# Re-plan of the slot schedule for the interleaved retention and MoE work, with the A-bank assignment and the state-update order revised to match

A Trainium2 kernel in raw Bass, reviewed for correctness before it was run.

## The reference

~~~python
import numpy as np
import jax
import jax.numpy as jnp
def _softmax(x, axis=-1):
    return jax.nn.softmax(x, axis=axis)
def _gelu(x):
    return jax.nn.gelu(x, approximate=True)
def _silu(x):
    return jax.nn.silu(x)
def _sigmoid(x):
    return jax.nn.sigmoid(x)
def _layernorm(x, axis=-1, eps=1e-05):
    m = jnp.mean(x, axis=axis, keepdims=True)
    v = jnp.var(x, axis=axis, keepdims=True)
    return (x - m) / jnp.sqrt(v + eps)
def _scatter_add(tgt, idx, src, axis=0):
    return tgt.at[idx].add(src)
def _segment_sum(src, seg, n):
    return jax.ops.segment_sum(src, seg, n)
kernel_name = 'mk_seq_postln_d1_jaxref_r4_cda07f'
def setup_inputs(seed: int=0):
    np.random.seed(seed)
    _w = jnp.asarray
    def _L0_attn_setup():
        import jax, jax.numpy as jnp
        import numpy as np
        EMBED_DIM = 256
        VALUE_DIM = 512
        NUM_HEADS = 8
        KEY_DIM = EMBED_DIM // NUM_HEADS
        HEAD_DIM = VALUE_DIM // NUM_HEADS
        EPS = 1e-05
        B, S = (2, 512)
        def _xavier(k, shape, gain):
            a = gain * np.sqrt(6.0 / (shape[0] + shape[1]))
            return jax.random.uniform(k, shape, jnp.float32, -a, a)
        def _rel_pos(slen):
            lin = jnp.linspace(0.0, 1.0, KEY_DIM // 2)
            angle = jnp.repeat(1.0 / 10000.0 ** lin, 2)
            decay = jnp.log1p(-2.0 ** (-5.0 - jnp.arange(NUM_HEADS, dtype=jnp.float32)))
            idx = jnp.arange(slen, dtype=jnp.float32)
            sin = jnp.sin(idx[:, None] * angle[None, :])
            cos = jnp.cos(idx[:, None] * angle[None, :])
            diff = idx[:, None] - idx[None, :]
            m = jnp.where(diff[None] >= 0, jnp.exp(diff[None] * decay[:, None, None]), 0.0)
            m = m / jnp.sqrt(m.sum(-1, keepdims=True))
            return (sin, cos, m)
        def _rotate_every_two(x):
            x1 = x[..., ::2]
            x2 = x[..., 1::2]
            return jnp.stack((-x2, x1), axis=-1).reshape(x.shape)
        key = jax.random.key(seed)
        ks = jax.random.split(key, 6)
        g = 2.0 ** (-2.5)
        return {'x': jax.random.normal(ks[0], (B, S, EMBED_DIM), jnp.float32), 'wq': _xavier(ks[1], (EMBED_DIM, EMBED_DIM), g), 'wk': _xavier(ks[2], (EMBED_DIM, EMBED_DIM), g), 'wv': _xavier(ks[3], (EMBED_DIM, VALUE_DIM), g), 'wg': _xavier(ks[4], (EMBED_DIM, VALUE_DIM), g), 'wo': _xavier(ks[5], (VALUE_DIM, EMBED_DIM), 1.0)}
    _L0_attn_in = _L0_attn_setup()
    def _L0_ffn_setup():
        import jax, jax.numpy as jnp
        import numpy as np
        BEST_K = 2
        def _expert(xf, w1, w3, w2):
            return jax.nn.silu(xf @ w1) * (xf @ w3) @ w2
        key = jax.random.key(seed)
        ks = jax.random.split(key, 9)
        E, S_sh, D, H = (8, 2, 256, 128)
        B, S = (2, 512)
        w = lambda k, shape: jax.random.normal(k, shape, dtype=jnp.float32) * 0.02
        return {'x': jax.random.normal(ks[0], (B, S, D), dtype=jnp.float32), 'router_w': w(ks[1], (D, E)), 'router_b': jnp.zeros((E,), dtype=jnp.float32), 'routed_w1': w(ks[2], (E, D, H)), 'routed_w3': w(ks[3], (E, D, H)), 'routed_w2': w(ks[4], (E, H, D)), 'shared_w1': w(ks[5], (S_sh, D, H)), 'shared_w3': w(ks[6], (S_sh, D, H)), 'shared_w2': w(ks[7], (S_sh, H, D))}
    _L0_ffn_in = _L0_ffn_setup()
    _d = {'L0_attn_x': _L0_attn_in['x'], 'L0_attn_wq': _L0_attn_in['wq'], 'L0_attn_wk': _L0_attn_in['wk'], 'L0_attn_wv': _L0_attn_in['wv'], 'L0_attn_wg': _L0_attn_in['wg'], 'L0_attn_wo': _L0_attn_in['wo'], 'L0_ffn_router_w': _L0_ffn_in['router_w'], 'L0_ffn_router_b': _L0_ffn_in['router_b'], 'L0_ffn_routed_w1': _L0_ffn_in['routed_w1'], 'L0_ffn_routed_w3': _L0_ffn_in['routed_w3'], 'L0_ffn_routed_w2': _L0_ffn_in['routed_w2'], 'L0_ffn_shared_w1': _L0_ffn_in['shared_w1'], 'L0_ffn_shared_w3': _L0_ffn_in['shared_w3'], 'L0_ffn_shared_w2': _L0_ffn_in['shared_w2']}
    _x0 = _d['L0_attn_x']
    _d['L0_attn_x'] = jax.random.normal(jax.random.fold_in(jax.random.key(seed), 1), (8, 1024, 256), dtype=_x0.dtype)
    del _x0
    return _d
def reference(L0_attn_x, L0_attn_wq, L0_attn_wk, L0_attn_wv, L0_attn_wg, L0_attn_wo, L0_ffn_router_w, L0_ffn_router_b, L0_ffn_routed_w1, L0_ffn_routed_w3, L0_ffn_routed_w2, L0_ffn_shared_w1, L0_ffn_shared_w3, L0_ffn_shared_w2):
    def _L0_attn_ref(x, wq, wk, wv, wg, wo):
        import jax, jax.numpy as jnp
        import numpy as np
        EMBED_DIM = 256
        VALUE_DIM = 512
        NUM_HEADS = 8
        KEY_DIM = EMBED_DIM // NUM_HEADS
        HEAD_DIM = VALUE_DIM // NUM_HEADS
        EPS = 1e-05
        B, S = (2, 512)
        def _xavier(k, shape, gain):
            a = gain * np.sqrt(6.0 / (shape[0] + shape[1]))
            return jax.random.uniform(k, shape, jnp.float32, -a, a)
        def _rel_pos(slen):
            lin = jnp.linspace(0.0, 1.0, KEY_DIM // 2)
            angle = jnp.repeat(1.0 / 10000.0 ** lin, 2)
            decay = jnp.log1p(-2.0 ** (-5.0 - jnp.arange(NUM_HEADS, dtype=jnp.float32)))
            idx = jnp.arange(slen, dtype=jnp.float32)
            sin = jnp.sin(idx[:, None] * angle[None, :])
            cos = jnp.cos(idx[:, None] * angle[None, :])
            diff = idx[:, None] - idx[None, :]
            m = jnp.where(diff[None] >= 0, jnp.exp(diff[None] * decay[:, None, None]), 0.0)
            m = m / jnp.sqrt(m.sum(-1, keepdims=True))
            return (sin, cos, m)
        def _rotate_every_two(x):
            x1 = x[..., ::2]
            x2 = x[..., 1::2]
            return jnp.stack((-x2, x1), axis=-1).reshape(x.shape)
        b, s, _ = x.shape
        sin, cos, mask = _rel_pos(s)
        q = x @ wq
        k = x @ wk * KEY_DIM ** (-0.5)
        v = x @ wv
        g = x @ wg
        q = q.reshape(b, s, NUM_HEADS, KEY_DIM).transpose(0, 2, 1, 3)
        k = k.reshape(b, s, NUM_HEADS, KEY_DIM).transpose(0, 2, 1, 3)
        qr = q * cos + _rotate_every_two(q) * sin
        kr = k * cos + _rotate_every_two(k) * sin
        vr = v.reshape(b, s, NUM_HEADS, HEAD_DIM).transpose(0, 2, 1, 3)
        qk = jnp.einsum('bhik,bhjk->bhij', qr, kr) * mask[None]
        denom = jnp.clip(jnp.abs(jax.lax.stop_gradient(qk).sum(-1, keepdims=True)), 1.0, None)
        qk = qk / denom
        out = jnp.einsum('bhij,bhjd->bihd', qk, vr)
        out = out * jax.lax.rsqrt(jnp.mean(out * out, axis=-1, keepdims=True) + EPS)
        out = out.reshape(b, s, VALUE_DIM)
        out = jax.nn.silu(g) * out
        return out @ wo
    def _L0_ffn_ref(x, router_w, router_b, routed_w1, routed_w3, routed_w2, shared_w1, shared_w3, shared_w2):
        import jax, jax.numpy as jnp
        import numpy as np
        BEST_K = 2
        def _expert(xf, w1, w3, w2):
            return jax.nn.silu(xf @ w1) * (xf @ w3) @ w2
        B, S, D = x.shape
        T = B * S
        xf = x.reshape(T, D)
        logits = xf @ router_w + router_b
        topk_vals, topk_idx = jax.lax.top_k(logits, BEST_K)
        sparse = jnp.full_like(logits, -jnp.inf)
        sparse = sparse.at[jnp.arange(T)[:, None], topk_idx].set(topk_vals)
        gates = jax.nn.softmax(sparse, axis=-1)
        routed = jax.vmap(_expert, in_axes=(None, 0, 0, 0))(xf, routed_w1, routed_w3, routed_w2)
        routed_out = jnp.einsum('etd,te->td', routed, gates)
        shared_out = jax.vmap(_expert, in_axes=(None, 0, 0, 0))(xf, shared_w1, shared_w3, shared_w2).sum(axis=0)
        return (routed_out + shared_out).reshape(B, S, D)
    x = L0_attn_x
    x = _layernorm(x + _L0_attn_ref(x, L0_attn_wq, L0_attn_wk, L0_attn_wv, L0_attn_wg, L0_attn_wo), axis=-1)
    x = _layernorm(x + _L0_ffn_ref(x, L0_ffn_router_w, L0_ffn_router_b, L0_ffn_routed_w1, L0_ffn_routed_w3, L0_ffn_routed_w2, L0_ffn_shared_w1, L0_ffn_shared_w3, L0_ffn_shared_w2), axis=-1)
    return x
_drawn_inputs = setup_inputs
def setup_inputs(seed=0):
    import zlib
    import numpy as np
    out = dict(_drawn_inputs(seed))
    spreads = {'L0_ffn_router_b': (0.0, 0.8)}
    factors = {'L0_ffn_router_w': 7.813,
     'L0_ffn_routed_w1': 6.756,
     'L0_ffn_routed_w3': 6.674,
     'L0_ffn_routed_w2': 6.676,
     'L0_ffn_shared_w1': 3.405,
     'L0_ffn_shared_w3': 3.36,
     'L0_ffn_shared_w2': 3.363}
    for name, (base, spread) in spreads.items():
        noise = np.random.default_rng([zlib.crc32(name.encode()), seed]).standard_normal(out[name].shape)
        drawn = base * np.exp(spread * noise) if base else spread * noise
        out[name] = jnp.asarray(drawn.astype(out[name].dtype))
    for name, factor in factors.items():
        out[name] = (out[name] * factor).astype(out[name].dtype)
    return out
~~~

## The kernel before

This version passed the check below.

Parts that the change does not touch are left out, as marked.

~~~python
import math
from contextlib import ExitStack
import numpy as np
import concourse.bass as bass
from concourse import mybir
BATCH, SEQ, D = 8, 1024, 256
HEADS, KD, HD = 8, 32, 64
VD = HEADS * HD
EXPERTS, SHARED, HID = 8, 2, 128
EPS = 1e-5
P = 128
TPG = 4
GPB = SEQ // (P * TPG)
CHUNKS = SEQ // P
NG = BATCH * GPB
GT = TPG * P
KC = D // P
VC = VD // P
HG = HEADS // 4
HE = HD + 1
OW = 4 * HE
NE = SHARED + EXPERTS
EW = KC * HID * 2 + D
PROJ = 3
PAD = 3.0e38
CONST_WIDTHS = [("gamma", 2 * HEADS), ("cos", CHUNKS * KD), ("sin", CHUNKS * KD), ("causal", P),
                ("block", HG * OW), ("gamma_chunk", HG), ("rowsum", CHUNKS * HEADS), ("ident", P)]
CONST_AT, _at = {}, 0
for _name, _width in CONST_WIDTHS:
    CONST_AT[_name] = (_at, _at + _width)
    _at += _width
CONSTS = _at
LATE = ("NORM", "YT", "WO", "X1", "X1T", "LOGITS")
SLOT = """NORM QK V YT G F WO QKT F X1 F X1T F LOGITS SCORES F F OUT F""".split()
SLOT_FIRST = """NORM QK V YT G F WO QKT F X1 X1T F LOGITS F SCORES F F OUT F""".split()
SLOTS = [SLOT_FIRST, SLOT, SLOT, SLOT]
AHEAD = ("YT",)
def feed_forward_steps(g):
    before = g.before(1)
    steps = [("H3", NE - 1, before), ("W", NE - 2, before), ("W", NE - 1, before)] if before.exists() else []
    steps += [(part, i, g) for part, i in (("H1", 0), ("H3", 0), ("H1", 1), ("H3", 1), ("H1", 2), ("W", 1), ("H3", 2))]
    for i in range(3, NE):
        steps += [("H1", i, g), ("H3", i, g), ("W", i - 1, g)]
    return steps[:-2]
def schedule(ga, gf):
    steps = feed_forward_steps(gf) if gf else []
    out = []
    for t in range(TPG) if ga else ():
        for n, part in enumerate(SLOTS[t]):
            if part == "F":
                own = all(p in ("F", "OUT") for p in SLOTS[t][n:]) and t == TPG - 1
                take = len(steps) if own and "F" not in SLOTS[t][n + 1:] else min(1, len(steps))
                if t == 0 and steps and steps[0][2] is gf and "X1T" in SLOTS[t][n:]:
                    take = 0
                out += [steps.pop(0) for _ in range(take)]
            elif part in LATE:
                if t:
                    out.append((part, t - 1, ga))
                elif gf:
                    out.append((part, TPG - 1, gf))
            else:
                out.append((part, t, ga))
                if part == "OUT" and t == 0 and gf and gf.before(1).exists():
                    out.append(("RESULT", 0, gf.before(1)))
    if not ga:
        out = [(part, TPG - 1, gf) for part in LATE] + steps[:3] + [("RESULT", 0, gf.before(1))] + steps[3:]
        out += [("H3", NE - 1, gf), ("W", NE - 2, gf), ("W", NE - 1, gf), ("RESULT", 0, gf)]
    return out
def sums_in_halves(parts):
    out = []
    for n, (part, i, g) in enumerate(parts):
        if part == "W":
            out.append(("SUM1", i, g))
            if n + 1 == len(parts) or parts[n + 1][0] not in AHEAD:
                out.append(("SUM2", i, g))
        else:
            out.append((part, i, g))
            if n and parts[n - 1][0] == "W" and part in AHEAD:
                out.append(("SUM2",) + parts[n - 1][1:])
    return out
class Group:
    def __init__(self, b, at):
        self.b, self.at = b, at
        self.p = at % GPB
    def tiles(self, t, per=1):
        return self.b * (per * CHUNKS) + per * (TPG * self.at + t + 1)
    def experts(self, i, per=1):
        return self.b * (per * NE * GPB) + per * (NE * self.at + i + 1)
    def down(self, i):
        return self.experts(max(i, -1) or 1, 2)
    def groups(self, per=1, k=1):
        return self.b * (per * GPB) + per * (self.at + k)
    def rows(self, per):
        return self.b * per + per * (self.at // GPB + 1)
    def states(self, chunk, per=1, updates=CHUNKS - 1):
        return self.b * (per * updates) + per * (self.at // GPB * updates + chunk)
    def index(self):
        return self.b * GPB + self.at
    def first(self):
        return isinstance(self.b, int) and self.index() == 0
    def exists(self):
        return not isinstance(self.b, int) or self.index() >= 0
    def before(self, k):
        return Group(self.b, self.at - k)
def positive(value):
    return not isinstance(value, int) or value > 0
def retention_moe_kernel(nc, x, xT, w_att, w_wo, w_ffn, w_router, b_router, consts, out):
    f32, f32r = mybir.dt.float32, mybir.dt.float32r
    ALU, ACT, AX = mybir.AluOpType, mybir.ActivationFunctionType, mybir.AxisListType
    x_v = x.rearrange("(g t p) d -> g p t d", t=TPG, p=P)
    out_v = out.rearrange("(g t p) d -> g p t d", t=TPG, p=P)
    with ExitStack() as ctx:
        def sb(name, shape, dt=f32):
            return ctx.enter_context(nc.sbuf_tensor(name, shape, dt))
        def sem(name):
            return ctx.enter_context(nc.semaphore(name))
# ... lines 117 to 167 left out
        A = ctx.enter_context(nc.psum_tensor("A", [P, 4, 512], f32))
        F = ctx.enter_context(nc.psum_tensor("F", [P, 4, 512], f32))
# ... lines 170 to 202 left out
        FIRST_PARTS = PROJ + 1
# ... lines 204 to 218 left out
        def _(sp):
            def load_xT(g):
                if not g.first():
                    sp.wait_ge(x_low, g.before(1).tiles(TPG - 1))
                sp.dma_start(xraw[:, :, :], xT[g.index()]).then_inc(s_xT, 16)
            def load_x(g):
                if positive(g.groups(1, -1)):
                    sp.wait_ge(ln_step, g.before(2).tiles(TPG - 1, 3))
                sp.dma_start(xres[:, g.p, :, :], x_v[g.index()]).then_inc(s_x[g.p], 16)
            def store(g):
                sp.wait_ge(result_sb, g.groups(TPG))
                sp.dma_start(out_v[g.index()], x1[:, g.p, :, :]).then_inc(s_out, 16)
            for n, (src, width, _, _) in enumerate(parts):
                if n == 1:
                    load_xT(Group(0, 0))
                    sp.dma_start(cst[:, :], consts).then_inc(s_cst, 16)
                if n == FIRST_PARTS:
                    load_x(Group(0, 0))
                    sp.dma_start(wr[:, :, :], w_router).then_inc(s_router, 16)
                    sp.dma_start(br[:, :], b_router).then_inc(s_router, 16)
                if n == len(parts) - 1:
                    load_xT(Group(0, 1))
                if n >= 2:
                    sp.wait_ge(w_low, n - 1)
                sp.dma_start(stage[n % 2][:, 0:width], src).then_inc(s_stage[n % 2], 16)
            sp.wait_ge(w_low, len(parts))
            load_x(Group(0, 1))
            load_xT(Group(0, 2))
# ... lines 247 to 257 left out
        def _(pe):
            def split_product(o, pairs):
                for k, (lhsT, rhs) in enumerate(pairs):
                    last = pe.matmul(o, lhsT, rhs, start=(k == 0), stop=(k == len(pairs) - 1))
                return last
            def project(g, t, j, bank, done):
                q = t % 2
                pairs = [(a[:, q, k, :], w[:, j, k, :]) for a, w in ((x_h, watt_h), (x_h, watt_l), (x_l, watt_h))
                         for k in range(KC)]
                split_product(A[:, bank, :], pairs).then_inc(done, 1)
            def group(ga, gf):
                for part, t, g in schedule(ga, gf):
                    c = TPG * g.p + t
                    if part == "QK":
                        pe.wait_ge(x_low, g.tiles(t))
                        if g.first() and t == 0:
                            pe.wait_ge(w_low, 1)
                        if positive(g.states(c, HG)):
                            pe.wait_ge(state_sb, g.states(c, HG))
                        project(g, t, 0, 0, qk_proj)
                    elif part == "V":
                        if g.first() and t == 0:
                            pe.wait_ge(w_low, 2)
                        project(g, t, 1, 1, v_proj)
                    elif part == "X1T":
                        pe.wait_ge(x1_sb, g.tiles(t))
                        for k in range(KC):
                            last = pe.transpose(A[:, 2, k * P:(k + 1) * P], x1[:, g.p, t, k * P:(k + 1) * P], ident)
                        last.then_inc(x1T_ps, 1)
                    elif part == "G":
                        if g.first() and t == 0:
                            pe.wait_ge(w_low, 3)
                        if positive(g.tiles(t - 1)):
                            pe.wait_ge(gated_sb, g.tiles(t - 1, HG))
                        project(g, t, 2, 2, g_proj)
                    elif part == "LOGITS":
                        pe.wait_ge(x1T_sb, g.tiles(t))
                        if g.first() and t == 0:
                            pe.wait_ge(s_router, 32)
                        if ga:
                            pe.wait_ge(qk_scaled, g.tiles(t + 1))
                        for k in range(KC):
                            last = pe.matmul(A[:, 0, 0:EXPERTS], x1T[:, k, :], wr[:, k, :],
                                             start=(k == 0), stop=(k == KC - 1))
                        last.then_inc(logits_ps, 1)
                    elif part == "QKT":
                        pe.wait_ge(qk_rot, g.tiles(t))
                        for k in range(4):
                            last = pe.transpose(A[:, 3, k * P:(k + 1) * P], qk[:, t % 2, k * P:(k + 1) * P], ident)
                        last.then_inc(qkT_ps, 1)
                    elif part == "SCORES":
                        pe.wait_ge(qkT_sb, g.tiles(t))
                        if positive(g.tiles(t - 1)):
                            pe.wait_ge(logits_sb, g.tiles(t - 1))
                            pe.wait_ge(x1T_low, g.tiles(t - 1))
                        pe.wait_ge(v_sb, g.tiles(t))
                        for h in range(HEADS):
                            r, m = h % 4, h // 4
                            last = pe.matmul(A[:, r, m * P:(m + 1) * P], qkT[r * KD:(r + 1) * KD, HG + m, :],
                                             qkT[r * KD:(r + 1) * KD, m, :], start=True, stop=True,
                                             tile_position=(r * KD, 0))
                        last.then_inc(scores_ps, 1)
                    elif part == "OUT":
                        pe.wait_ge(scores_sb, g.tiles(t, 2))
                        if c:
                            pe.wait_ge(state_sb, g.states(c, HG))
                        for m in range(HG):
                            if c:
                                pe.matmul(A[:, 2 + m, 0:OW], qkT[:, m, :], state[:, m, :], start=True, stop=False,
                                          skip_group_check=True)
                            for r in range(4):
                                last = pe.matmul(A[:, 2 + m, r * HE:(r + 1) * HE], scores[:, r, m, :],
                                                 v[:, 4 * m + r, :], start=(c == 0 and r == 0), stop=(r == 3),
                                                 skip_group_check=True)
                        last.then_inc(out_ps, 1)
                        if c < CHUNKS - 1:
                            for m in range(HG):
                                last = pe.matmul(A[:, m, 0:OW], qk[:, t % 2, (HG + m) * P:(HG + m + 1) * P],
                                                 v[:, 4 * m:4 * m + 4, :].rearrange("p h e -> p (h e)"),
                                                 start=True, stop=True)
                            last.then_inc(state_ps, 1)
                    elif part == "YT":
                        pe.wait_ge(y_sb, g.tiles(t))
                        for k in range(VC):
                            last = pe.transpose(A[:, 3, k * P:(k + 1) * P], y[:, k * P:(k + 1) * P], ident)
                        last.then_inc(yT_ps, 1)
                    elif part == "WO":
                        pe.wait_ge(yT_high, g.tiles(t))
                        if ga:
                            pe.wait_ge(gate_sb, g.tiles(t + 1))
                        if g.first() and t == 0:
                            pe.wait_ge(w_low, FIRST_PARTS)
                        o = A[:, 2, 0:D]
                        for w in (wo_h, wo_l):
                            for k in range(VC):
                                pe.matmul(o, yT_h[:, k, :], w[:, k, :], start=(w is wo_h and k == 0), stop=False)
                        pe.wait_ge(yT_low, g.tiles(t))
                        for k in range(VC):
                            last = pe.matmul(o, yT_l[:, k, :], wo_h[:, k, :], start=False, stop=(k == VC - 1))
                        last.then_inc(wo_ps, 1)
                    elif part in ("H1", "H3"):
                        i, w = t, (w1 if part == "H1" else w3)
                        if part == "H1":
                            if i == 0:
                                pe.wait_ge(x1T_low, g.tiles(TPG - 1))
                                if g.first():
                                    pe.wait_ge(w_low, len(parts))
                            if positive(g.experts(i - 1)):
                                pe.wait_ge(act1_sb, g.experts(i - 1))
                        else:
                            if positive(g.experts(i - 1)):
                                pe.wait_ge(hid_sb, g.experts(i - 1))
                        pairs = [(w(wf, i, k), a[:, g.p, k, :]) for wf, a in ((wf_h, x1_h), (wf_l, x1_h), (wf_h, x1_l))
                                 for k in range(KC)]
                        split_product(F[:, 0 if part == "H1" else 1, :], pairs).then_inc(
                            h1_ps if part == "H1" else h3_ps, 1)
                    elif part == "W":
                        i = t
                        pe.wait_ge(hid_low, g.experts(i))
                        if positive(g.experts(i - (2 if i == 1 else 1), 4)):
                            pe.wait_ge(sum_sb, g.experts(i - (2 if i == 1 else 1), 4))
                        for s in range(TPG):
                            cut = slice(s * P, (s + 1) * P)
                            pairs = [(a[:, e % 2, cut], w2(w, e)) for e in ((0, 1) if i == 1 else (i,))
                                     for a, w in ((hid_h, wf_h), (hid_h, wf_l), (hid_l, wf_h))]
                            last = split_product(F[:, 2 + s // 2, (s % 2) * D:(s % 2 + 1) * D], pairs)
                            if s % 2:
                                last.then_inc(ffn_ps, 2 if i == 1 else 1)
            pe.wait_ge(s_cst, 16)
            whole_run(pe, group)
        @block.scalar
        def _(act):
            def split_x(g, t):
                if t == 0:
                    act.wait_ge(s_xT, g.groups(16))
                if positive(g.tiles(t - 2)):
                    act.wait_ge(g_proj, g.tiles(t - 2))
                act.activation(x_h[:, t % 2, :, :], xraw[:, :, t * P:(t + 1) * P], ACT.Copy).then_inc(x_high, 1)
            def next_x(g, t):
                if t < TPG - 1:
                    split_x(g, t + 1)
                else:
                    split_x(Group(g.b, g.at + 1), 0)
            def weight(n):
                _, width, high, _ = parts[n]
                act.wait_ge(s_stage[n % 2], 16 * (n // 2 + 1))
                act.activation(high, stage[n % 2][:, 0:width], ACT.Copy).then_inc(w_high, 1)
            def group(ga, gf):
                for part, t, g in schedule(ga, gf):
                    if part == "V":
                        act.wait_ge(v_proj, g.tiles(t))
                        act.activation(v[:, :, 0:HD], A[:, 1, :].rearrange("p (h e) -> p h e", h=HEADS),
                                       ACT.Copy).then_inc(v_sb, 1)
                    elif part == "X1T":
                        act.wait_ge(x1T_ps, g.tiles(t))
                        src = A[:, 2, 0:D].rearrange("p (k n) -> p k n", k=KC)
                        act.activation(x1T[:, :, :], src, ACT.Copy).then_inc(x1T_sb, 1)
                        if t == 0 and positive(g.before(2).experts(NE - 1)):
                            act.wait_ge(h3_ps, g.before(2).experts(NE - 1))
                        act.activation(x1_h[:, g.p, :, t * P:(t + 1) * P], src, ACT.Copy).then_inc(x1T_high, 1)
                    elif part == "G":
                        act.wait_ge(g_proj, g.tiles(t))
                        if positive(g.tiles(t - 1)):
                            act.wait_ge(gated_sb, g.tiles(t - 1, HG))
                        act.activation(gate[:, :], A[:, 2, :], ACT.Silu).then_inc(gate_sb, 1)
                    elif part == "LOGITS" and t == TPG - 1:
                        act.wait_ge(offset_sb, g.groups())
                        act.activation(share[:, :, :], offset[:, :, :], ACT.Tanh).then_inc(share_sb, 1)
                    elif part == "QKT":
                        act.wait_ge(qkT_ps, g.tiles(t))
                        if positive(g.tiles(t - 1)):
                            act.wait_ge(out_ps, g.tiles(t - 1))
                        act.activation(qkT[:, :, :], A[:, 3, :].rearrange("p (k n) -> p k n", k=4),
                                       ACT.Copy).then_inc(qkT_sb, 1)
                        next_x(g, t)
                    elif part == "OUT":
                        act.wait_ge(out_ps, g.tiles(t))
                        if positive(g.tiles(t - 1)):
                            act.wait_ge(meansq_sb, g.tiles(t - 1))
                        act.activation(squares[:, :, :].rearrange("p (m r) e -> p m (r e)", m=HG), A[:, 2:4, 0:OW],
                                       ACT.Square, scale=float(HD) ** -0.5).then_inc(sq_sb, 1)
                        if gf is None:
                            for n in range(FIRST_PARTS + 3 * t, min(FIRST_PARTS + 3 * t + 3, len(parts))):
                                weight(n)
                    elif part == "YT":
                        act.wait_ge(yT_ps, g.tiles(t))
                        act.activation(yT_h[:, :, :], A[:, 3, :].rearrange("p (k n) -> p k n", k=VC),
                                       ACT.Copy).then_inc(yT_high, 1)
                    elif part == "H1":
                        act.wait_ge(h1_ps, g.experts(t))
                        if positive(g.experts(t - 1)):
                            act.wait_ge(hid_sb, g.experts(t - 1))
                        act.activation(act1[:, :], F[:, 0, :], ACT.Silu).then_inc(act1_sb, 1)
                    elif part == "H3":
                        act.wait_ge(hid_sb, g.experts(t))
                        if positive(g.down(t - 2)):
                            act.wait_ge(ffn_ps, g.down(t - 2))
                        act.activation(hid_h[:, t % 2, :], hid[:, t % 2, :], ACT.Copy).then_inc(hid_high, 1)
# ... lines 456 to 461 left out
        def _(pool):
            def split_x(g, t):
                pool.wait_ge(x_high, g.tiles(t))
                if positive(g.tiles(t - 2)):
                    pool.wait_ge(g_proj, g.tiles(t - 2))
                pool.tensor_tensor(x_l[:, t % 2, :, :], xraw[:, :, t * P:(t + 1) * P],
                                   x_h[:, t % 2, :, :].bitcast(f32), ALU.subtract).then_inc(x_low, 1)
            def next_x(g, t):
                if t < TPG - 1:
                    split_x(g, t + 1)
                else:
                    split_x(Group(g.b, g.at + 1), 0)
            def group(ga, gf):
                for part, t, g in schedule(ga, gf):
                    c = TPG * g.p + t
                    if part == "QK":
# ... lines 478 to 483 left out
                        for lo, hi in ((0, half), (half, KD)):
                            s = sin[:, c:c + 1, lo:hi].to_broadcast([P, 2 * HEADS, half])
                            pool.tensor_tensor(dst[:, :, lo:hi], src[:, :, half - lo:KD - lo], s,
                                               ALU.mult).then_inc(qk_sin, 1)
                    elif part == "QKT":
                        next_x(g, t)
# ... lines 490 to 518 left out
        def _(dve):
# ... lines 520 to 523 left out
            def group(ga, gf):
                for part, t, g in sums_in_halves(schedule(ga, gf)):
                    c = TPG * g.p + t
                    if part == "QK":
                        dve.wait_ge(qk_proj, g.tiles(t))
                        if positive(g.tiles(t - 1)):
                            dve.wait_ge(qk_sin, g.tiles(t - 1, 2))
                        heads = lambda a: a.rearrange("p (h k) -> p h k", k=KD)
                        dve.tensor_tensor(heads(qk_s[:, :]), heads(A[:, 0, :]),
                                          gamma.unsqueeze(2).to_broadcast([P, 2 * HEADS, KD]),
                                          ALU.mult).then_inc(qk_scaled, 1)
                        dve.wait_ge(qk_scaled, g.tiles(t))
                        dve.tensor_tensor(heads(qk_c[:, :]), heads(qk_s[:, :]),
                                          cos[:, c:c + 1, :].to_broadcast([P, 2 * HEADS, KD]),
                                          ALU.mult).then_inc(qk_cos, 1)
                    elif part == "G":
                        dve.wait_ge(qk_cos, g.tiles(t))
                        dve.wait_ge(qk_sin, g.tiles(t, 2))
                        dve.tensor_tensor(qk[:, t % 2, :], qk_c[:, :], qk_w[:, :], ALU.add).then_inc(qk_rot, 1)
                    elif part == "X1T":
                        dve.wait_ge(x1T_high, g.tiles(t))
                        cut = slice(t * P, (t + 1) * P)
                        dve.tensor_tensor(x1_l[:, g.p, :, cut], A[:, 2, 0:D].rearrange("p (k n) -> p k n", k=KC),
                                          x1_h[:, g.p, :, cut].bitcast(f32), ALU.subtract).then_inc(x1T_low, 1)
                    elif part == "LOGITS":
                        dve.wait_ge(logits_ps, g.tiles(t))
                        dve.tensor_tensor(logits[:, t, 0:EXPERTS], A[:, 0, 0:EXPERTS], br[:, :],
                                          ALU.add).then_inc(logits_sb, 1)
                        if t == TPG - 1:
                            route(g)
                    elif part == "SCORES":
                        dve.wait_ge(scores_ps, g.tiles(t))
                        for m in range(2):
                            dve.tensor_tensor(
                                scores[:, 2 * m:2 * m + 2, :, :].rearrange("p b m n -> p (b m) n"),
                                A[:, 2 * m:2 * m + 2, 0:2 * P].rearrange("p b (m n) -> p b m n", m=2),
                                causal.unsqueeze(1).to_broadcast([P, 4, P]), ALU.mult).then_inc(scores_sb, 1)
                    elif part == "OUT":
                        retention_out(g, t, c)
                        if gf is None:
                            for n in range(FIRST_PARTS + 3 * t, min(FIRST_PARTS + 3 * t + 3, len(parts))):
                                weight(n)
                    elif part == "NORM":
                        retention_norm(g, t)
                    elif part == "YT":
                        dve.wait_ge(yT_high, g.tiles(t))
                        dve.tensor_tensor(yT_l[:, :, :], A[:, 3, :].rearrange("p (k n) -> p k n", k=VC),
                                          yT_h[:, :, :].bitcast(f32), ALU.subtract).then_inc(yT_low, 1)
                    elif part == "WO":
                        layer_norm(g, t)
                    elif part == "X1":
                        layer_norm_apply(g, t)
                    elif part == "H3":
                        dve.wait_ge(act1_sb, g.experts(t))
                        dve.wait_ge(h3_ps, g.experts(t))
                        if positive(g.experts(max(t - 2, -1))):
                            dve.wait_ge(hid_low, g.experts(max(t - 2, -1)))
                        dve.tensor_tensor(hid[:, t % 2, :], F[:, 1, :], act1[:, :], ALU.mult).then_inc(hid_sb, 1)
                    elif part in ("SUM1", "SUM2"):
                        add_expert(g, t, 0 if part == "SUM1" else 1)
                        if (part, t) == ("SUM2", NE - 1):
                            moments_out(g)
                    elif part == "RESULT":
                        layer_norm_out(g)
            def hold():
                dve.sem_inc(held, 1)
            def retention_out(g, t, c):
                four = lambda a: a.rearrange("p (r e) -> p r e", e=HE)
                dve.wait_ge(sq_sb, g.tiles(t))
                dve.tensor_reduce(sumsq[:, :], squares[:, :, 0:HD], AX.X, ALU.add).then_inc(norm_step, 1)
                dve.tensor_tensor(denom[:, :], squares[:, :, HD], rowsum[:, c, :], ALU.max).then_inc(norm_step, 1)
                dve.wait_ge(norm_step, g.tiles(t, 2))
                dve.scalar_tensor_tensor(meansq[:, :], denom[:, :], HD * EPS, sumsq[:, :], ALU.mult,
                                         ALU.add).then_inc(meansq_sb, 1)
                dve.wait_ge(gate_sb, g.tiles(t))
                for m in range(HG):
                    dve.tensor_tensor(gated[:, m * 4 * HD:(m + 1) * 4 * HD].rearrange("p (r e) -> p r e", e=HD),
                                      four(A[:, 2 + m, 0:OW])[:, :, 0:HD],
                                      gate[:, m * 4 * HD:(m + 1) * 4 * HD].rearrange("p (r e) -> p r e", e=HD),
                                      ALU.mult).then_inc(gated_sb, 1)
                if c < CHUNKS - 1:
                    dve.wait_ge(state_ps, g.states(c + 1))
                    if c == 0:
                        dve.tensor_tensor(state[:, :, :], A[:, 0:2, 0:OW], block_decay, ALU.mult)\
                            .then_inc(state_sb, HG)
                    else:
                        dve.tensor_tensor(state_new[:, :, :], A[:, 0:2, 0:OW], block_decay, ALU.mult)\
                            .then_inc(state_upd, 1)
                        dve.wait_ge(state_upd, g.states(c, 1, CHUNKS - 2))
                        for m in range(HG):
                            dve.scalar_tensor_tensor(state[:, m, :], state[:, m, :], gamma_chunk[:, m:m + 1],
                                                     state_new[:, m, :], ALU.mult, ALU.add).then_inc(state_sb, 1)
            def retention_norm(g, t):
                dve.wait_ge(rms_sb, g.tiles(t))
                dve.wait_ge(gated_sb, g.tiles(t, HG))
                dve.tensor_tensor(y[:, :].rearrange("p (h e) -> p h e", e=HD),
                                  gated[:, :].rearrange("p (h e) -> p h e", e=HD),
                                  rms[:, :].unsqueeze(2).to_broadcast([P, HEADS, HD]), ALU.mult).then_inc(y_sb, 1)
            def layer_norm(g, t):
                dve.wait_ge(wo_ps, g.tiles(t))
                if t == 0:
                    dve.wait_ge(s_x[g.p], g.rows(16))
                dve.tensor_tensor(res[:, :], A[:, 2, 0:D], xres[:, g.p, t, :], ALU.add).then_inc(ln_step, 1)
                dve.wait_ge(ln_step, g.tiles(t, 3) - 2)
                dve.bn_stats(stats[:, :], res[:, :]).then_inc(ln_step, 1)
                dve.wait_ge(ln_step, g.tiles(t, 3) - 1)
                hold()
                dve.bn_aggr(moments[:, :], stats[:, :]).then_inc(ln_step, 1)
                dve.wait_ge(ln_step, g.tiles(t, 3))
                dve.tensor_scalar(var_eps[:, :], moments[:, 1:2], EPS, None, ALU.add).then_inc(var_sb, 1)
            def layer_norm_apply(g, t):
                dve.wait_ge(rstd_sb, g.tiles(t))
                if t == 0 and positive(g.groups(16, -1)):
                    dve.wait_ge(s_out, g.groups(16, -1))
                dve.tensor_scalar(x1[:, g.p, t, :], res[:, :], moments[:, 0:1], rstd[:, :], ALU.subtract,
                                  ALU.mult).then_inc(x1_sb, 1)
            def route(g):
                n = lambda k: g.groups(2 * TPG + 6, 0) + k
# ... lines 642 to 646 left out
                dve.tensor_copy(top2[:, :, 0:2], top8[:, :, 0:2]).then_inc(route_step, 1)
                dve.tensor_tensor(middle[:, :], top8[:, :, 0], top8[:, :, 1], ALU.add).then_inc(route_step, 1)
                dve.wait_ge(route_step, n(TPG + 2))
                dve.scalar_tensor_tensor(offset[:, :, :], middle[:, :].unsqueeze(2).to_broadcast([P, TPG, EXPERTS]),
                                         -0.5, logits[:, :, 0:EXPERTS], ALU.mult, ALU.add).then_inc(offset_sb, 1)
                for s in range(TPG):
                    dve.match_replace(without[:, s, :], top2[:, s, :], logits[:, s, :], -PAD).then_inc(route_step, 1)
# ... lines 654 to 656 left out
                dve.wait_ge(share_sb, g.groups())
                dve.tensor_scalar(half_share[:, :, :], share[:, :, :], 0.5, 0.5, ALU.mult, ALU.add)\
                    .then_inc(route_step, 1)
                dve.wait_ge(route_step, n(2 * TPG + 4))
                dve.tensor_tensor(gates[:, g.p, :, :], half_share[:, :, :], chosen[:, :, :], ALU.mult)\
                    .then_inc(route_step, 2)
            def add_expert(g, i, half):
                dve.wait_ge(ffn_ps, g.down(i) - 1 + half if i > 1 else g.down(i) - 2 + 2 * half)
                if i == 1:
                    acc = x1[:, g.p, 2 * half:2 * half + 2, :].rearrange("p t d -> p (t d)")
                    dve.tensor_tensor(acc, F[:, 2 + half, :], acc, ALU.add).then_inc(sum_sb, 4)
                    return
                if i == 2 and not half:
                    dve.wait_ge(route_step, g.groups(2 * TPG + 6))
                for s in (2 * half, 2 * half + 1):
                    dve.wait_ge(sum_sb, g.experts(1, 4) - 4 + 4 * half if i == 2 else g.experts(i - 1, 4) + s + 1 - TPG)
                    dve.scalar_tensor_tensor(x1[:, g.p, s, :], F[:, 2 + half, (s % 2) * D:(s % 2 + 1) * D],
                                             gates[:, g.p, s, i - SHARED:i - SHARED + 1], x1[:, g.p, s, :],
                                             ALU.mult, ALU.add).then_inc(sum_sb, 1)
            def moments_out(g):
                for s in range(TPG):
                    dve.wait_ge(sum_sb, g.experts(NE - 1, 4) + s + 1 - TPG)
                    dve.bn_stats(stats2[:, s, :], x1[:, g.p, s, :]).then_inc(ln2_step, 1)
                for s in range(TPG):
                    dve.wait_ge(ln2_step, g.groups(2 * TPG, 0) + s + 1)
                    hold()
                    dve.bn_aggr(moments2[:, s, :], stats2[:, s, :]).then_inc(ln2_step, 1)
                dve.wait_ge(ln2_step, g.groups(2 * TPG))
                dve.tensor_scalar(var_eps2[:, :], moments2[:, :, 1], EPS, None, ALU.add).then_inc(var2_sb, 1)
            def layer_norm_out(g):
                dve.wait_ge(rstd2_sb, g.groups())
                for s in range(TPG):
                    dve.tensor_scalar(x1[:, g.p, s, :], x1[:, g.p, s, :], moments2[:, s, 0:1], rstd2[:, s:s + 1],
                                      ALU.subtract, ALU.mult).then_inc(result_sb, 1)
            for n in range(FIRST_PARTS):
                weight(n)
# ... lines 693 to 723 left out
def kernel(**inputs):
# ... lines 725 to 748 left out
    args = [nc.dram_tensor(k, v.shape, _mybir.dt.from_np(v.dtype), kind="ExternalInput").ap()
            for k, v in arrays.items()]
    out = nc.dram_tensor("out", (BATCH * SEQ, D), _mybir.dt.float32, kind="ExternalOutput").ap()
# ... lines 752 to 755 left out
~~~

## The change

The change spreads the 29 feed-forward steps of a group evenly over the four tile slots. The last expert's steps (`last_steps`) are carried into the next group's first slot. It moves `WO` and `X1T` to PSUM bank A[3] and `QKT` to A[2], so the output projection no longer waits for the next tile's gate. The DVE drains the new state out of A[0:2] before the norm work, so that the next `QK` projection can wait on `state_upd` instead of the finished state.

~~~diff
--- before.py
+++ after.py
@@ -30,30 +30,34 @@
     CONST_AT[_name] = (_at, _at + _width)
     _at += _width
 CONSTS = _at
 LATE = ("NORM", "YT", "WO", "X1", "X1T", "LOGITS")
-SLOT = """NORM QK V YT G F WO QKT F X1 F X1T F LOGITS SCORES F F OUT F""".split()
-SLOT_FIRST = """NORM QK V YT G F WO QKT F X1 X1T F LOGITS F SCORES F F OUT F""".split()
-SLOTS = [SLOT_FIRST, SLOT, SLOT, SLOT]
+SLOT = """NORM QK V YT G WO F QKT F X1 X1T F LOGITS F SCORES F OUT F F""".split()
+SLOT_MORE = """NORM QK V YT G WO F QKT F X1 X1T F LOGITS F SCORES F F OUT F F""".split()
+SLOTS = [SLOT, SLOT, SLOT_MORE, SLOT]
 AHEAD = ("YT",)
+def last_steps(g):
+    return [("H1", NE - 1, g), ("W", NE - 3, g), ("H3", NE - 1, g), ("W", NE - 2, g), ("W", NE - 1, g)]
 def feed_forward_steps(g):
-    before = g.before(1)
-    steps = [("H3", NE - 1, before), ("W", NE - 2, before), ("W", NE - 1, before)] if before.exists() else []
-    steps += [(part, i, g) for part, i in (("H1", 0), ("H3", 0), ("H1", 1), ("H3", 1), ("H1", 2), ("W", 1), ("H3", 2))]
-    for i in range(3, NE):
-        steps += [("H1", i, g), ("H3", i, g), ("W", i - 1, g)]
-    return steps[:-2]
+    steps = [(part, i, g) for part, i in (("H1", 0), ("H3", 0), ("H1", 1), ("H3", 1), ("H1", 2), ("W", 1), ("H3", 2))]
+    for i in range(3, NE - 1):
+        steps += [("H1", i, g), ("H3", i, g)] + ([("W", i - 1, g)] if i < NE - 2 else [])
+    return steps
 def schedule(ga, gf):
-    steps = feed_forward_steps(gf) if gf else []
     out = []
-    for t in range(TPG) if ga else ():
-        for n, part in enumerate(SLOTS[t]):
+    if not ga:
+        for n, step in enumerate(last_steps(gf.before(1))):
+            out += [step] + ([(LATE[n], TPG - 1, gf)] if n < 3 else [])
+        out += [(part, TPG - 1, gf) for part in LATE[3:]] + [("RESULT", 0, gf.before(1))]
+        return out + feed_forward_steps(gf) + last_steps(gf) + [("RESULT", 0, gf)]
+    steps = []
+    if gf:
+        steps = (last_steps(gf.before(1)) if gf.before(1).exists() else []) + feed_forward_steps(gf)
+    for t in range(TPG):
+        for part in SLOTS[t]:
             if part == "F":
-                own = all(p in ("F", "OUT") for p in SLOTS[t][n:]) and t == TPG - 1
-                take = len(steps) if own and "F" not in SLOTS[t][n + 1:] else min(1, len(steps))
-                if t == 0 and steps and steps[0][2] is gf and "X1T" in SLOTS[t][n:]:
-                    take = 0
-                out += [steps.pop(0) for _ in range(take)]
+                if steps:
+                    out.append(steps.pop(0))
             elif part in LATE:
                 if t:
                     out.append((part, t - 1, ga))
                 elif gf:
@@ -61,12 +65,9 @@
             else:
                 out.append((part, t, ga))
                 if part == "OUT" and t == 0 and gf and gf.before(1).exists():
                     out.append(("RESULT", 0, gf.before(1)))
-    if not ga:
-        out = [(part, TPG - 1, gf) for part in LATE] + steps[:3] + [("RESULT", 0, gf.before(1))] + steps[3:]
-        out += [("H3", NE - 1, gf), ("W", NE - 2, gf), ("W", NE - 1, gf), ("RESULT", 0, gf)]
-    return out
+    return out + steps
 def sums_in_halves(parts):
     out = []
     for n, (part, i, g) in enumerate(parts):
         if part == "W":
@@ -271,19 +272,19 @@
                     if part == "QK":
                         pe.wait_ge(x_low, g.tiles(t))
                         if g.first() and t == 0:
                             pe.wait_ge(w_low, 1)
-                        if positive(g.states(c, HG)):
-                            pe.wait_ge(state_sb, g.states(c, HG))
+                        if positive(g.states(c)):
+                            pe.wait_ge(state_upd, g.states(c))
                         project(g, t, 0, 0, qk_proj)
                     elif part == "V":
                         if g.first() and t == 0:
                             pe.wait_ge(w_low, 2)
                         project(g, t, 1, 1, v_proj)
                     elif part == "X1T":
                         pe.wait_ge(x1_sb, g.tiles(t))
                         for k in range(KC):
-                            last = pe.transpose(A[:, 2, k * P:(k + 1) * P], x1[:, g.p, t, k * P:(k + 1) * P], ident)
+                            last = pe.transpose(A[:, 3, k * P:(k + 1) * P], x1[:, g.p, t, k * P:(k + 1) * P], ident)
                         last.then_inc(x1T_ps, 1)
                     elif part == "G":
                         if g.first() and t == 0:
                             pe.wait_ge(w_low, 3)
@@ -301,10 +302,11 @@
                                              start=(k == 0), stop=(k == KC - 1))
                         last.then_inc(logits_ps, 1)
                     elif part == "QKT":
                         pe.wait_ge(qk_rot, g.tiles(t))
+                        pe.wait_ge(gate_sb, g.tiles(t))
                         for k in range(4):
-                            last = pe.transpose(A[:, 3, k * P:(k + 1) * P], qk[:, t % 2, k * P:(k + 1) * P], ident)
+                            last = pe.transpose(A[:, 2, k * P:(k + 1) * P], qk[:, t % 2, k * P:(k + 1) * P], ident)
                         last.then_inc(qkT_ps, 1)
                     elif part == "SCORES":
                         pe.wait_ge(qkT_sb, g.tiles(t))
                         if positive(g.tiles(t - 1)):
@@ -341,18 +343,15 @@
                         for k in range(VC):
                             last = pe.transpose(A[:, 3, k * P:(k + 1) * P], y[:, k * P:(k + 1) * P], ident)
                         last.then_inc(yT_ps, 1)
                     elif part == "WO":
-                        pe.wait_ge(yT_high, g.tiles(t))
-                        if ga:
-                            pe.wait_ge(gate_sb, g.tiles(t + 1))
+                        pe.wait_ge(yT_low, g.tiles(t))
                         if g.first() and t == 0:
                             pe.wait_ge(w_low, FIRST_PARTS)
-                        o = A[:, 2, 0:D]
+                        o = A[:, 3, 0:D]
                         for w in (wo_h, wo_l):
                             for k in range(VC):
                                 pe.matmul(o, yT_h[:, k, :], w[:, k, :], start=(w is wo_h and k == 0), stop=False)
-                        pe.wait_ge(yT_low, g.tiles(t))
                         for k in range(VC):
                             last = pe.matmul(o, yT_l[:, k, :], wo_h[:, k, :], start=False, stop=(k == VC - 1))
                         last.then_inc(wo_ps, 1)
                     elif part in ("H1", "H3"):
@@ -409,9 +408,9 @@
                         act.activation(v[:, :, 0:HD], A[:, 1, :].rearrange("p (h e) -> p h e", h=HEADS),
                                        ACT.Copy).then_inc(v_sb, 1)
                     elif part == "X1T":
                         act.wait_ge(x1T_ps, g.tiles(t))
-                        src = A[:, 2, 0:D].rearrange("p (k n) -> p k n", k=KC)
+                        src = A[:, 3, 0:D].rearrange("p (k n) -> p k n", k=KC)
                         act.activation(x1T[:, :, :], src, ACT.Copy).then_inc(x1T_sb, 1)
                         if t == 0 and positive(g.before(2).experts(NE - 1)):
                             act.wait_ge(h3_ps, g.before(2).experts(NE - 1))
                         act.activation(x1_h[:, g.p, :, t * P:(t + 1) * P], src, ACT.Copy).then_inc(x1T_high, 1)
@@ -426,9 +425,9 @@
                     elif part == "QKT":
                         act.wait_ge(qkT_ps, g.tiles(t))
                         if positive(g.tiles(t - 1)):
                             act.wait_ge(out_ps, g.tiles(t - 1))
-                        act.activation(qkT[:, :, :], A[:, 3, :].rearrange("p (k n) -> p k n", k=4),
+                        act.activation(qkT[:, :, :], A[:, 2, :].rearrange("p (k n) -> p k n", k=4),
                                        ACT.Copy).then_inc(qkT_sb, 1)
                         next_x(g, t)
                     elif part == "OUT":
                         act.wait_ge(out_ps, g.tiles(t))
@@ -542,9 +541,9 @@
                         dve.tensor_tensor(qk[:, t % 2, :], qk_c[:, :], qk_w[:, :], ALU.add).then_inc(qk_rot, 1)
                     elif part == "X1T":
                         dve.wait_ge(x1T_high, g.tiles(t))
                         cut = slice(t * P, (t + 1) * P)
-                        dve.tensor_tensor(x1_l[:, g.p, :, cut], A[:, 2, 0:D].rearrange("p (k n) -> p k n", k=KC),
+                        dve.tensor_tensor(x1_l[:, g.p, :, cut], A[:, 3, 0:D].rearrange("p (k n) -> p k n", k=KC),
                                           x1_h[:, g.p, :, cut].bitcast(f32), ALU.subtract).then_inc(x1T_low, 1)
                     elif part == "LOGITS":
                         dve.wait_ge(logits_ps, g.tiles(t))
                         dve.tensor_tensor(logits[:, t, 0:EXPERTS], A[:, 0, 0:EXPERTS], br[:, :],
@@ -588,8 +587,14 @@
             def hold():
                 dve.sem_inc(held, 1)
             def retention_out(g, t, c):
                 four = lambda a: a.rearrange("p (r e) -> p r e", e=HE)
+                if c < CHUNKS - 1:
+                    dve.wait_ge(state_ps, g.states(c + 1))
+                    if positive(g.states(c, HG)):
+                        dve.wait_ge(state_sb, g.states(c, HG))
+                    dve.tensor_tensor(state_new[:, :, :], A[:, 0:2, 0:OW], block_decay, ALU.mult)\
+                        .then_inc(state_upd, 1)
                 dve.wait_ge(sq_sb, g.tiles(t))
                 dve.tensor_reduce(sumsq[:, :], squares[:, :, 0:HD], AX.X, ALU.add).then_inc(norm_step, 1)
                 dve.tensor_tensor(denom[:, :], squares[:, :, HD], rowsum[:, c, :], ALU.max).then_inc(norm_step, 1)
                 dve.wait_ge(norm_step, g.tiles(t, 2))
@@ -601,16 +606,12 @@
                                       four(A[:, 2 + m, 0:OW])[:, :, 0:HD],
                                       gate[:, m * 4 * HD:(m + 1) * 4 * HD].rearrange("p (r e) -> p r e", e=HD),
                                       ALU.mult).then_inc(gated_sb, 1)
                 if c < CHUNKS - 1:
-                    dve.wait_ge(state_ps, g.states(c + 1))
+                    dve.wait_ge(state_upd, g.states(c + 1))
                     if c == 0:
-                        dve.tensor_tensor(state[:, :, :], A[:, 0:2, 0:OW], block_decay, ALU.mult)\
-                            .then_inc(state_sb, HG)
+                        dve.tensor_copy(state[:, :, :], state_new[:, :, :]).then_inc(state_sb, HG)
                     else:
-                        dve.tensor_tensor(state_new[:, :, :], A[:, 0:2, 0:OW], block_decay, ALU.mult)\
-                            .then_inc(state_upd, 1)
-                        dve.wait_ge(state_upd, g.states(c, 1, CHUNKS - 2))
                         for m in range(HG):
                             dve.scalar_tensor_tensor(state[:, m, :], state[:, m, :], gamma_chunk[:, m:m + 1],
                                                      state_new[:, m, :], ALU.mult, ALU.add).then_inc(state_sb, 1)
             def retention_norm(g, t):
@@ -622,9 +623,9 @@
             def layer_norm(g, t):
                 dve.wait_ge(wo_ps, g.tiles(t))
                 if t == 0:
                     dve.wait_ge(s_x[g.p], g.rows(16))
-                dve.tensor_tensor(res[:, :], A[:, 2, 0:D], xres[:, g.p, t, :], ALU.add).then_inc(ln_step, 1)
+                dve.tensor_tensor(res[:, :], A[:, 3, 0:D], xres[:, g.p, t, :], ALU.add).then_inc(ln_step, 1)
                 dve.wait_ge(ln_step, g.tiles(t, 3) - 2)
                 dve.bn_stats(stats[:, :], res[:, :]).then_inc(ln_step, 1)
                 dve.wait_ge(ln_step, g.tiles(t, 3) - 1)
                 hold()
~~~

## The check

The check is the build for the chip, then a run in the instruction-level simulator with its race detector on. The run must end, and the outputs must be finite and agree with the reference within bounds. The ways it can end:

A. it passes
B. a data race: two accesses to the same memory (SBUF, PSUM or DRAM) that nothing orders, a PSUM bank conflict among them
C. a semaphore race: a wait that different increments can meet, or an increment or clear that is not ordered with a wait and can change what the wait sees
D. deadlock or hang: instructions wait on each other for ever, whether the build finds the cycle, the simulator stops, or the run times out
E. NaN or inf turns up in an output or on the way
F. wrong values: finite, but they differ from the reference by more than the check allows
G. a read of memory that was never written or still holds another tile's data, or an access out of bounds
H. the build refuses the kernel: no space, an operand or instruction that the hardware rules do not allow, or a check of the builder such as low-precision accumulation
I. the chip stops the program with an error

## The review, before the run

PE, ACT, Pool and DVE all walk the same list from `schedule(ga, gf)`, each in program order. A wait can deadlock if its producer stands later in that list.

**Bank A[0]/A[1].**
- `QK` now waits `state_upd >= g.states(c)`. `retention_out` increments it once for every c < 7, so 7 per row, which matches `states` with its default `updates`.
- The DVE's later wait `g.states(c + 1)` matches the same count.
- `state_sb` still gains 2 per update, 14 per row. The early write of `state_new` waits for `state_sb`, so its last readers are done.
- `LOGITS` waits `qk_scaled`, and `SCORES` waits `logits_sb` and `v_sb`. Safe.

**Bank A[2].** `G` waits `gated_sb`, and the DVE took `sq_sb` before that. `QKT` has the new `pe.wait_ge(gate_sb, g.tiles(t))`. `SCORES` waits `qkT_sb`. Safe.

**Bank A[3].**
- `YT` follows `y_sb`, which follows the gated reads.
- `WO` waits `yT_low`, which follows both the ACT and the DVE read of YT.
- `X1T` waits `x1_sb`, which follows the `res` read.
- `SCORES` waits `x1T_low`.
- The Trainium skill's PSUM page says two engines must not touch one bank and quadrant together. These chains keep them apart.

**Feed-forward counts.** `feed_forward_steps` gives 24 steps and `last_steps` 5: ten H1, ten H3, nine W. The slots hold 7+7+8+7 = 29 F places, so steady state fits exactly. `W 7` precedes `H3 9`, as the `ffn_ps` wait for the `hid_h` buffer needs.

**Steady-state slot 0.** The five F places up to `SCORES` take the previous group's H1 9, W 7, H3 9, W 8 and W 9. `RESULT` follows `OUT`, and only then comes H1 0 of `gf`. `X1T(3, gf)` is already past. Safe.

**First group with a feed-forward.** Here ga = Group(0,1) and gf = Group(0,0).
- `gf.before(1)` is Group(0,-1) with index -1, so `exists()` is false and `last_steps` is omitted. The list of steps then starts with `("H1", 0, gf)`.
- The old code held this back with `if t == 0 and steps and steps[0][2] is gf and "X1T" in SLOTS[t][n:]: take = 0`. The new branch is only `if steps: out.append(steps.pop(0))`.
- Slot 0 becomes NORM(3,gf), QK(0), V(0), YT(3,gf), G(0), WO(3,gf), **H1 0 (gf)**, QKT(0), **H3 0 (gf)**, X1(3,gf), X1T(3,gf), and so on.

At H1 0 the PE executes `pe.wait_ge(x1T_low, g.tiles(TPG - 1))`, with value 0 + (0 + 3 + 1) = 4. During group(Group(0,0), None) only X1T for tiles 0, 1 and 2 was emitted, because late parts run one slot behind. So `x1T_low` stands at 3.

The fourth increment comes from the DVE after `x1T_high` from ACT, which needs `x1T_ps` from the PE transposes of X1T(3, gf). Those stand behind the blocked wait on the same in-order PE stream.

ACT is stuck in the same place, waiting `h1_ps` for H1 0 before it can reach X1T. The DVE blocks in H3 0 on `act1_sb` before `layer_norm_apply(gf, 3)`. No engine can supply the fourth count.

`whole_run` is not shown. However, the late parts of tile 3 are emitted only when the previous group is `gf`, so the second attention group must be called with gf = Group(0,0). The `exists()` tests serve just this call.

**Before that point.** Group(0,0) has no F steps, and its bank order was checked above, so no race should come earlier. The final call with ga None puts X1T before `feed_forward_steps(gf)` and is sound. `tensor_copy(state, state_new)` is ordered by `state_upd`, and its numerics match the old direct product.

The place that deserves the least trust is the F branch of `schedule` for slot 0 when `gf` has no predecessor.

A 3%, B 2%, C 1%, D 92%, E 0.5%, F 0.5%, G 0.5%, H 0.3%, I 0.2%.

Forecast: D.

## The result

The version deadlocked.

~~~text
DeadlockException: Deadlock detected!
simulate(): machine quiescent with 6 timeline(s) still parked — deadlock:
  core 0 I-2767: parked on SemWait { wait: SyncWait { sync_type: semaphore, id: 154, ant_name: Some("h1_ps"), wait_mode: sem_ge_imm, wait_value: Some(1), wait_reg: None }, receive_overhead_ns: 8 }
  core 0 I-2769: parked on DeviceAcquire { device: Engine { engine: Activation, component: WAIT_STAGE }, role: OTHER, parts: DeviceParts { mask: 65535, mode: 0 } }
  core 0 I-3418: parked on SemWait { wait: SyncWait { sync_type: semaphore, id: 111, ant_name: Some("x_high"), wait_mode: sem_ge_imm, wait_value: Some(6), wait_reg: None }, receive_overhead_ns: 8 }
  core 0 I-4014: parked on SemWait { wait: SyncWait { sync_type: semaphore, id: 156, ant_name: Some("act1_sb"), wait_mode: sem_ge_imm, wait_value: Some(1), wait_reg: None }, receive_overhead_ns: 11 }
  core 0 I-483: parked on SemWait { wait: SyncWait { sync_type: semaphore, id: 148, ant_name: Some("x1T_low"), wait_mode: sem_ge_imm, wait_value: Some(4), wait_reg: None }, receive_overhead_ns: 12 }
  core 0 I-88: parked on SemWait { wait: SyncWait { sync_type: semaphore, id: 112, ant_name: Some("x_low"), wait_mode: sem_ge_imm, wait_value: Some(8), wait_reg: None }, receive_overhead_ns: 0 }
  Core 0: DVE waits for ACT, ACT waits for PE, PE waits for DVE.
  The program has branches, so an instruction said to be still to come may never run.
  Core 0: DVE is stuck at I-4014 (EventSemaphore, just before kernel.py:580): act1_sb (Sem156) is 0 and must be >= 1. ACT I-2767 (Activation, kernel.py:449) would add 1, but ACT is stuck at it; 39 more instructions would add to it.
  Core 0: ACT is stuck at I-2767 (Activation, kernel.py:449): h1_ps (Sem154) is 0 and must be >= 1. PE I-489 (Matmult, kernel.py:262) would add 1, but comes 6 instructions after I-483, where PE is stuck; 39 more instructions would add to it.
  Core 0: PE is stuck at I-483 (EventSemaphore, just before kernel.py:262): x1T_low (Sem148) is 3 and must be >= 4. DVE I-4019 (TensorTensor, kernel.py:545) would add 1, but comes 3 instructions after I-4014, where DVE is stuck; 12 more instructions would add to it.
  Core 0: SP is stuck at I-88 (DMACopy, kernel.py:224): x_low (Sem112) is 5 and must be >= 8. PL I-3419 (TensorTensor, kernel.py:466) would add 1, but comes 1 instruction after I-3418, where PL is stuck; 11 more instructions would add to it.
[cut]
~~~

## The repair

A later version passed the same check. Against the failing version:

~~~diff
--- before.py
+++ after.py
@@ -45,24 +45,26 @@
 def schedule(ga, gf):
     out = []
     if not ga:
         for n, step in enumerate(last_steps(gf.before(1))):
             out += [step] + ([(LATE[n], TPG - 1, gf)] if n < 3 else [])
         out += [(part, TPG - 1, gf) for part in LATE[3:]] + [("RESULT", 0, gf.before(1))]
         return out + feed_forward_steps(gf) + last_steps(gf) + [("RESULT", 0, gf)]
     steps = []
     if gf:
-        steps = (last_steps(gf.before(1)) if gf.before(1).exists() else []) + feed_forward_steps(gf)
+        steps = [step if gf.before(1).exists() else None for step in last_steps(gf.before(1))]
+        steps += feed_forward_steps(gf)
     for t in range(TPG):
         for part in SLOTS[t]:
             if part == "F":
-                if steps:
-                    out.append(steps.pop(0))
+                step = steps.pop(0) if steps else None
+                if step:
+                    out.append(step)
             elif part in LATE:
                 if t:
                     out.append((part, t - 1, ga))
                 elif gf:
                     out.append((part, TPG - 1, gf))
             else:
                 out.append((part, t, ga))
                 if part == "OUT" and t == 0 and gf and gf.before(1).exists():
                     out.append(("RESULT", 0, gf.before(1)))
~~~

## Which parts matter

Each of these was run through the same check:

- only the part of the repair at lines 58 to 59 (from `if steps:`) of the failing version: deadlocked, as before

## Why

The fault is a schedule order in which a wait stands ahead of work that it depends on, on the same in-order engine.

The old `schedule` held the feed-forward steps of `gf` back in slot 0 until `X1T` was past: `if t == 0 and steps and steps[0][2] is gf and "X1T" in SLOTS[t][n:]:` then `take = 0`. The change drops that guard. Its F branch is only `if steps:` followed by `out.append(steps.pop(0))`. In the steady state this is sound. The five entries of `last_steps(gf.before(1))` fill the first five F places of slot 0, and `H1 0` of `gf` falls in the sixth, after `OUT`.

For `ga` = Group(0,1) and `gf` = Group(0,0), `gf.before(1)` has index -1, so `exists()` is false and those five entries are left out. `H1 0` moves up to the first F place, right after `WO`. Slot 0 then runs: NORM 3, QK 0, V 0, YT 3, G 0, WO 3, H1 0, QKT 0, H3 0, X1 3, X1T 3.

The wait in `H1 0` is `pe.wait_ge(x1T_low, g.tiles(TPG - 1))`, which is 0 + (0 + 3 + 1) = 4. During Group(0,0) itself the late parts ran only for tiles 0, 1 and 2, so `x1T_low` is 3, as the tool reports.

Each of the three stuck engines has its blocked step ahead of what another needs:

- The PE waits in `H1 0` for `x1T_low`. Its matmuls for `h1_ps` (I-489) and its transposes of X1T 3 come after.
- ACT, at the activation of `H1 0` (I-2767), waits for `h1_ps`. Its X1T copies come after.
- The DVE waits in `H3 0` for `act1_sb`, which that activation would raise. Its `x1_l` subtraction, the fourth increment of `x1T_low` (I-4019), comes after, behind X1.

So the DVE waits for ACT, ACT for the PE, and the PE for the DVE. The other two parked engines follow from this. The Pool waits for `x_high` 6, which ACT raises in QKT 0, behind `H1 0`. SP's `load_xT(Group(0, 2))` waits for `x_low` 8.

The repair builds the list as `[step if gf.before(1).exists() else None for step in last_steps(gf.before(1))]`. With no predecessor, five `None` entries take the first five F places, and `H1 0` stands in the sixth, as in every later call that has an attention group. X1T 3 is then past on all three engines. The real order changes, so this is a cure. The 5 + 24 entries still fill exactly the 29 F places, so no blank reaches `return out + steps`.

The consuming lines, `step = steps.pop(0) if steps else None` and `if step:`, cure nothing alone. Run by themselves they deadlocked as before, because without blanks they pick the same steps in the same order. They are needed so that a blank is skipped. The first part alone was not run; by the code it would append `None` to a list that the engines unpack as `part, t, g`.

Two blanks would already put `H1 0` behind X1T, since only two F places precede it. That, and putting the old guard back, are not run. The bank moves and the state-update rewrite have no part in the fault; the repair leaves them as they are, and that version passed. The body of `whole_run` is not printed, but the parked counts fit the second attention group.

## On a chip

It would hang on a chip too: in the code's own order no engine can raise `x1T_low` to 4, so three engines would wait for ever. The Trainium skill's "Debugging Trainium Hangs" page lists an unsatisfiable set of semaphore waits as a cause of kernel hangs. No chip run is shown.

## The review in hindsight

The review was right in letter and cause. The deciding step was to trace the first call with a feed-forward separately from the steady state: it saw that `exists()` is false for index -1, that the old `take = 0` guard was gone, and that `H1 0` therefore comes right after `WO`.

It then put numbers on the wait, "value 0 + (0 + 3 + 1) = 4" against 3 increments from the previous group, and checked that each of PE, ACT and DVE blocks before its own share of X1T 3. The tool names the same three engines, the same semaphores and the same values, 3 against 4.

It inferred the call with `gf` = Group(0,0) from the rule for late parts instead of from the call itself, and said so; the run bears that out. Its findings that the bank and state changes are sound agree with the repaired version, which keeps them and passed.

## What to carry to other kernels

When a schedule is generated from a list that fills numbered places, trace the first trip separately: if the entries carried over from a predecessor are missing, everything behind them moves up and may overtake its own producers. When a change removes a guard that held steps back, find what now gives the same order in every case, the first one included. Compare the wait's value with the increments already emitted at that point, and check on each engine that the missing one does not stand behind a blocked step.
